# A change to a kernel

A Trainium2 kernel in Tile for eight cores. Each change is traced through the code before it is run; then its result is given, and at the end why.

## The inputs

From the reference program:

~~~python
kernel_name = 'mk_conv_preact_d2_conv_nchw16_9132c0'
~~~

The reference program's inputs, by name, type and shape, before any split over the cores:

~~~text
x: bfloat16 [4, 16, 256, 256]
L0_conv_conv_w: bfloat16 [400, 16, 3, 3]
L0_conv_conv_b: bfloat16 [400]
L1_conv_base_weight: bfloat16 [16, 16, 9, 9]
L1_conv_spline_weight: bfloat16 [16, 16, 9, 9, 8]
L1_conv_spline_scaler: bfloat16 [16, 16, 9, 9]
L1_conv_bias_weight: bfloat16 [16]
~~~

## The kernel

This version passes the check below. Parts that the changes do not touch are left out, as marked.

~~~python
import ml_dtypes
import numpy as np
import concourse.bass as bass
from concourse import libnrt, mybir
BF = mybir.dt.bfloat16
F16 = mybir.dt.float16
F32 = mybir.dt.float32
ALU = mybir.AluOpType
ACT = mybir.ActivationFunctionType
AX = mybir.AxisListType
RING = [0, 1, 2, 3, 5, 6, 7, 8]
U_GROUPS = [
    [(6, 1, 3), (11, 2, 2), (16, 1, 3)],
    [(0, 1, 5), (5, 5, 3)],
    [(20, 1, 5), (9, 5, 3)],
]
PITCH = 260
WROWS = 136
G8 = [list(range(8))]
SEL = 1.0 / 256.0
SHIFT = 60.0
SCALE = float(np.exp(-SHIFT)) * SEL
LIMIT = 140.0
PL = 66 * 256
PLANE = WROWS * PITCH
TW = 488
def input_shard_spec():
    return {"x": (("core_a", "core_b"), None, None, None)}
def _tables():
# ... lines 30 to 46 left out
    tab = np.zeros((8, 128, TW), np.float32)
    hf = p // 64
    f = (p // 16) % 4
    dd = np.array([0, 2, 1, 3])[f]
# ... lines 51 to 54 left out
    for core in range(8):
        h = core & 1
        t = tab[core]
        for k in range(8):
            t[:, k] = 0.5 if k // 2 == core // 2 else 0.0
        m0 = np.where(hf == 0, float(h == 1), 1.0)
        m1 = np.where(hf == 1, float(h == 0), 1.0)
        t[:, 8], t[:, 9] = m0, m1
        t[:, 10], t[:, 11] = g0 * (1 - m0), g0 * (1 - m1)
        t[:, 12], t[:, 13] = gm0 * (1 - m0), gm0 * (1 - m1)
        t[:, 14] = np.where((hf == 0) & (dd == 0) & (h == 0), 0.0, 1.0)
        t[:, 15] = np.where((hf == 1) & (dd == 3) & (h == 1), 0.0, 1.0)
        t[:, 16] = np.where((p // 16) % 2 == 0, float(h == 1), float(h == 0))
        t[:, 17] = 1.5 - f
# ... lines 69 to 88 left out
def kernel(tc, ins, outs):
# ... lines 90 to 92 left out
    bw, sw = ins["L1_conv_base_weight"], ins["L1_conv_spline_weight"]
    sc, bias = ins["L1_conv_spline_scaler"], ins["L1_conv_bias_weight"]
    guard_np, perm_np, tab_np = _tables()
    guard_d = nc.inline_tensor(guard_np, name="guard_tab")
# ... lines 97 to 100 left out
    xwh = nc.dram_tensor("x_halo", [16, 2, 5 * PITCH], BF)
    xw = nc.dram_tensor("xw_groups", [8, 16, 21, PITCH], BF)
    x1d = nc.dram_tensor("x1_rows", [2, 16, 66, 256], BF)
    wspl_d = nc.dram_tensor("w_spline", [2, 4, 16, 144], F16)
    wbase_d = nc.dram_tensor("w_base", [16, 144], F16)
    gath = nc.dram_tensor("gath_rows", [4, 16, 256, 256], BF)
    pid = nc.sync.partition_id()
    h128 = (pid % 2) * 128
    def raw_rows(o, dims):
        src = x[0, :, bass.ds(h128, 128), :]
        return bass.AP(src.tensor, src.offset + o, dims)
    ctx = tc.sbuf_pool(name="const", bufs=1)
    const = ctx.__enter__()
    tab = const.tile([128, TW], F32, name="tab")
    mats = tab[:, 104:488]
    sel = const.tile([128, 2, 32], BF, name="sel")
    bias_p = const.tile([128, 1], F32, name="bias_p")
    bias_b = const.tile([128, 1], BF, name="bias_b")
    w1 = const.tile([128, 384], BF, name="w1")
    w2 = const.tile([128, 128], BF, name="w2")
    xj = const.tile([128, 8, 2, 256], BF, name="xj")
    xc = const.tile([128, 8, 2, 256], BF, name="xc")
    xh = const.tile([32, 256], BF, name="xh")
    xch = const.tile([32, 256], BF, name="xch")
    xct2 = const.tile([128, 2, 16, PITCH], BF, name="xct2")
    xcts = [xct2[:, i] for i in range(2)]
    x1h = const.tile([32, 256], BF, name="x1h")
    st2 = const.tile([128, 8, 6], F32, name="st2")
    wt = const.tile([128, 2, 4, 3, 32], F16, name="wt")
    ws = const.tile([128, 3, 32], F16, name="ws")
    eps1 = const.tile([128, 1], F32, name="eps1")
    okf = const.tile([128, 1], BF, name="okf")
    w1u = const.tile([128, 384], BF, name="w1u")
    w2u = const.tile([128, 128], BF, name="w2u")
    oneb = const.tile([128, 128], BF, name="oneb")
    ident = const.tile([128, 128], BF, name="ident")
    cnt_i = const.tile([1, 1], mybir.dt.int32, name="cnt_i")
    nc.vector.memset(oneb[:], 1.0)
    warm = const.tile([128, 1], F32, name="warm")
# ... lines 140 to 142 left out
    ev = const.tile([128, 8, 2], F32, name="ev")
    coll = tc.collective(replica_groups=G8, shared_outs=[gath[:, :, :, :], ev[:]], sems=len(sgroups) + 1)
    cc = coll.__enter__()
    order = tc.manual_schedule(engines={mybir.EngineType.PE, mybir.EngineType.Pool, mybir.EngineType.SP, mybir.EngineType.DVE, mybir.EngineType.Activation})
    order.__enter__()
    tctx = tc.sbuf_pool(name="t23", bufs=1, reuse_waits="tile")
    tp = tctx.__enter__()
    ynt = tp.tile([128, 4, 512], F32, name="ynt")
    ynx = [[ynt[:, 2 * i + k] for k in range(2)] for i in range(2)]
    fcount = [0]
    x1 = tp.tile([128, 8, 2, 256], BF, name="x1")
    t2 = tp.tile([128, 2, 33, 256], BF, name="t2")
    t3 = tp.tile([128, 32, 256], BF, name="t3")
    ptctx = tc.sbuf_pool(name="s1", bufs=2, reuse_waits="tile")
    s1 = ptctx.__enter__()
    scr = {id(t): [v, 0] for t, v in ((x1, x1[:].rearrange("p a b c -> p (a b c)")), (t2, t2[:].rearrange("p a r w -> p (a r w)")), (t3, t3[:].rearrange("p r w -> p (r w)")))}
    def carve(t, dims, dtype):
        rec = scr[id(t)]
        n = int(np.prod(dims))
        size = n * (2 if dtype == F32 else 1)
        v = rec[0][:, rec[1]:rec[1] + size]
        rec[1] += size + size % 2
        if dtype != BF:
            v = v.bitcast(dtype)
        ax = "abcd"[:len(dims)]
        return v.rearrange(f"p ({' '.join(ax)}) -> p {' '.join(ax)}", **{k: d for k, d in zip(ax, dims)})
    def offsets(t):
        res = []
        for (u0, us, n) in U_GROUPS[t]:
            dy, dx = u0 // 5 - 2, u0 % 5 - 2
            step = 1 if us == 1 else (2 if us == 2 else PITCH)
            res.append((dy, dx, step, n))
        return res
    def load_xt(xt, src, o, pl_, run, eng=None):
        for t in range(3):
            (eng or nc.sync).dma_start(
                xt[32 * t:32 * t + 16, :, :].rearrange("p r w -> p (r w)")[:, 0:run],
                bass.AP(src, o, [[pl_, 16], [1, run]]))
    def load_group(gi, pt=None, xt=None, engs=(nc.sync,)):
        if pt is None:
            pt = s1.tile([128, 3, 16, PITCH], BF, name="pt")
            xt = xcts[gi % 2]
        src, base, plane = xw, gi * (16 * 21 * PITCH) + 2 * PITCH, 21 * PITCH
        load_xt(xt, src, base + 2, plane, 16 * PITCH, engs[-1])
        i = 0
        for t in range(3):
            k0 = 0
            for (dy, dx, step, n) in offsets(t):
                o = base + (dy * PITCH + dx + 2)
                (engs[0] if i < 5 else engs[-1]).dma_start(
                    pt[16 * k0:16 * (k0 + n), t, :, :].rearrange("p r w -> p (r w)"),
                    bass.AP(src, o, [[step, n], [plane, 16], [1, 16 * PITCH]]),
                )
                k0 += n
                i += 1
        return pt, xt
    def load_halo(pv, xv):
        for t in range(3):
            nc.sync.dma_start(xv[32 * t:32 * t + 16], bass.AP(xwh, 2 * PITCH + 2, [[10 * PITCH, 16], [1, 1556]]))
            k0 = 0
            for (dy, dx, step, n) in offsets(t):
                nc.sync.dma_start(
                    pv[t][16 * k0:16 * (k0 + n)],
                    bass.AP(xwh, (2 + dy) * PITCH + dx + 2, [[step, n], [10 * PITCH, 16], [1, 1556]]))
                k0 += n
    def hpair(flat, o):
        return flat[:, o:o + 2600].rearrange("p (s w) -> p s w", s=2)[:, :, 0:256]
    with tc.sbuf_pool(name="init", bufs=1) as ini, tc.psum_pool(name="psi", bufs=1) as psi:
# ... lines 211 to 219 left out
        cs = ini.tile([128, 2], F32, name="cs")
        guard = ini.tile([128, 532], BF, name="guard")
        xo = carve(t2, (16, 256,), BF)
        xt_ = carve(t2, (16, 256,), BF)
        ab = carve(t2, (4096,), BF)
        hl = carve(x1, (5, 256), BF)[0:32]
        ahl = ini.tile([32, 1280], BF, name="ahl")
        aw1 = ini.tile([128, 384], F32, name="aw1")
        aw2 = ini.tile([128, 128], F32, name="aw2")
        st = ini.tile([128, 14, 6], F32, name="st")
        s12 = ini.tile([128, 2], F32, name="s12")
        mxs = ini.tile([128, 2], F32, name="mxs")
        r8 = ini.tile([128, 10], BF, name="r8")
        mv = ini.tile([128, 2], F32, name="mv")
        gs = ini.tile([128, 2, 2], F32, name="gs")
        va = ini.tile([128, 2], F32, name="va")
        sd = ini.tile([128, 2], F32, name="sd")
        rs = ini.tile([128, 2], F32, name="rs")
        nb = ini.tile([128, 2], F32, name="nb")
        hs = ini.tile([32, 2], F32, name="hs")
        vb = ini.tile([128, 2], F32, name="vb")
        nba = ini.tile([128, 1], F32, name="nba")
        vb2 = ini.tile([128, 3], F32, name="vb2")
        bs = ini.tile([128, 3], F32, name="bs")
        bm = ini.tile([128, 1], F32, name="bm")
        flag = ini.tile([128, 1], F32, name="flag")
        xn = carve(t2, (16, PITCH,), BF)
        hn = carve(x1, (5, PITCH), BF)[0:32]
        hm = carve(x1, (4, PITCH), BF)[0:32]
        wn = ini.tile([100, 4, 144], BF, name="wn")
        wr = ini.tile([100, 4, 145], BF, name="wr")
        bn = ini.tile([100, 4, 1], BF, name="bn")
        perm = ini.tile([100, 4, 384], BF, name="perm")
        junk = ini.tile([128, 2048], BF, name="junk")
# ... lines 254 to 263 left out
        for j in range(4):
            for r in range(2):
                p0 = 32 * j + 16 * r
                nc.sync.dma_start(xj[p0:p0 + 16].rearrange("p g q w -> p (g q) w"), raw_rows((2 * j + r) * 256, [[65536, 16], [2048, 16], [1, 256]]))
        nc.gpsimd.dma_start(guard[:], guard_d[:, :])
        nc.gpsimd.dma_start(bn[:], bass.AP(cb, 0, [[1, 100], [100, 4], [1, 1]]))
# ... lines 270 to 274 left out
        nc.gpsimd.memset(aw2[:], 0.0)
        wv = wn[:].rearrange("p i (c k) -> p i k c", k=9)
        rv = wr[:, :, 0:144].rearrange("p i (k c) -> p i k c", k=9)
        for a_, b_, n in ((0, 0, 4), (4, 5, 4), (8, 4, 1)):
            for i in range(4):
                nc.gpsimd.tensor_copy(rv[:, i, a_:a_ + n, :], wv[:, i, b_:b_ + n, :])
        nc.gpsimd.tensor_copy(wr[:, :, 144:145], bn[:])
        nc.gpsimd.memset(xn[:, :, 0:2], 0.0)
        nc.gpsimd.memset(xn[:, :, 258:260], 0.0)
        nc.gpsimd.memset(hn[:], 0.0)
        nc.gpsimd.memset(hm[:], 0.0)
        nc.gpsimd.dma_start(ident[:], ident_d[:, :])
        nc.gpsimd.dma_start(bias_b[:], bass.AP(bias, 0, [[0, 8], [1, 16], [1, 1]]))
        for t in range(3):
            nc.gpsimd.dma_start(xct2[32 * t + 16:32 * t + 18].rearrange("p a r w -> p (a r w)"), ones_d[:, :])
        nc.gpsimd.tensor_copy(sel[:].rearrange("p a b -> p (a b)"), tab[:, 40:104])
        pw1 = psi.tile([128, 384], F32, name="pw1")
        pw2 = psi.tile([128, 128], F32, name="pw2")
        for i in range(4):
            nc.tensor.matmul(pw1[:], lhsT=wr[:, i, 0:128], rhs=perm[:, i, :], start=(i == 0), stop=(i == 3))
        for t in range(3):
            for i in range(4):
                nc.tensor.matmul(pw2[32 * t:32 * t + 17, :], lhsT=wr[:, i, 128:145], rhs=perm[:, i, 128 * t:128 * t + 128], start=(i == 0), stop=(i == 3))
        for k in range(8):
            nc.vector.bn_stats(st[:, k, :], xo[:, 2 * k:2 * k + 2, :].rearrange("p r w -> p (r w)"))
# ... lines 300 to 303 left out
        xt8 = xt_[:, 12:16, :].rearrange("p r w -> p (r w)")
        nc.scalar.activation(junk[:, 0:1024], xt8, ACT.Identity, scale=1.0 / 8192, accum_out=s12[:, 0:1])
        nc.scalar.activation(junk[:, 0:1024], xt8, ACT.Square, scale=float(1.0 / np.sqrt(8192.0)), accum_out=s12[:, 1:2])
        nc.scalar.copy(w1u[:], pw1[:])
# ... lines 308 to 312 left out
        nc.vector.bn_aggr(mv[:], st[:].rearrange("p a b -> p (a b)"))
        nc.vector.scalar_tensor_tensor(mv[:, 1:2], mv[:, 0:1], mv[:, 0:1], mv[:, 1:2], ALU.mult, ALU.add)
        nc.vector.scalar_tensor_tensor(mv[:], mv[:], 0.875, s12[:], ALU.mult, ALU.add)
        pm = psi.tile([128, 2, 2], F32, name="pm")
        nc.tensor.matmul(pm[:, 0, :], lhsT=mats[:, 0:128], rhs=mv[:], start=True, stop=True)
        nc.tensor.matmul(pm[:, 1, :], lhsT=mats[:, 128:256], rhs=mv[:], start=True, stop=True)
        nc.vector.tensor_max(ab[:, 0:2048], ab[:, 0:2048], ab[:, 2048:4096])
        nc.vector.tensor_copy(gs[:], pm[:])
        nc.vector.tensor_mul(va[:], gs[:, :, 0], gs[:, :, 0])
        nc.vector.tensor_sub(va[:], gs[:, :, 1], va[:])
        nc.scalar.activation(sd[:], va[:], ACT.Sqrt, bias=eps1[:])
        nc.scalar.activation(ahl[:], hl[:].rearrange("p r w -> p (r w)"), ACT.Abs)
        nc.vector.reciprocal(rs[:], sd[:])
        nc.vector.scalar_tensor_tensor(nb[:], gs[:, :, 0], -1.0, rs[:], ALU.mult, ALU.mult)
        nc.vector.tensor_mul(hs[:, 0:1], rs[0:32, 1:2], tab[0:32, 16:17])
        nc.vector.tensor_mul(hs[:, 1:2], nb[0:32, 1:2], tab[0:32, 16:17])
        nc.vector.tensor_scalar(xn[:, :, 2:258], xo[:], rs[:, 0:1], nb[:, 0:1], ALU.mult, ALU.add)
        nc.scalar.activation(hm[:, :, 2:258], hl[:, 1:5, :], ACT.Identity, scale=hs[:, 0:1], bias=hs[:, 1:2])
        xns = xn[:].rearrange("p r w -> p (r w)")
        hmf = hm[:].rearrange("p r w -> p (r w)")
        def xw_dst(gi, r0, nr):
            return bass.AP(xw, gi * (16 * 21 * PITCH) + r0 * PITCH, [[21 * PITCH, 16], [1, nr * PITCH]])
        def write_group(gi, heng=nc.sync):
            heng.dma_start(xw_dst(gi, 0, 2), xns[gi - 1:128:8, 14 * PITCH:16 * PITCH] if gi else hmf[0:16, 0:2 * PITCH])
            nc.sync.dma_start(xw_dst(gi, 2, 16), xns[gi:128:8])
            nc.sync.dma_start(xw_dst(gi, 18, 3), xns[gi + 1:128:8, 0:3 * PITCH] if gi < 7 else hmf[16:32, PITCH:4 * PITCH])
        write_group(0, nc.scalar)
        pre = load_group(0, engs=(nc.sync, nc.scalar))
        write_group(1)
        nc.scalar.activation(hn[:, :, 2:258], hl[:], ACT.Identity, scale=rs[0:32, 1:2], bias=nb[0:32, 1:2])
        pre = [pre, load_group(1)]
        write_group(2)
# ... lines 345 to 351 left out
        pv_ = psi.tile([128, 2, 10], F32, name="pv_")
        for i in range(2):
            nc.tensor.matmul(pv_[:, i, 0:8], lhsT=guard[:, 128 * i:128 * i + 128], rhs=r8[:, 0:8], start=True, stop=True)
        nc.vector.tensor_max(ahl[:, 0:640], ahl[:, 0:640], ahl[:, 640:1280])
        nc.vector.tensor_max(ahl[:, 0:320], ahl[:, 0:320], ahl[:, 320:640])
        nc.vector.tensor_reduce(mxs[0:32, 1:2], ahl[:, 0:320], axis=AX.X, op=ALU.max)
        nc.vector.tensor_scalar(r8[0:32, 8:10], guard[0:32, 520:522], mxs[0:32, 1:2], None, ALU.mult)
        for i in range(2):
            nc.tensor.matmul(pv_[:, i, 8:10], lhsT=guard[0:32, 256 + 128 * i:384 + 128 * i], rhs=r8[0:32, 8:10], start=True, stop=True)
        nc.vector.tensor_reduce(vb[:], pv_[:], axis=AX.X, op=ALU.max)
        nc.vector.scalar_tensor_tensor(nba[:], nb[:, 1:2], -1.0, nb[:, 1:2], ALU.mult, ALU.max)
        nc.vector.tensor_scalar(vb[:], vb[:], rs[:, 1:2], nba[:], ALU.mult, ALU.add)
        nc.vector.scalar_tensor_tensor(vb[:, 1:2], guard[:, 527:528], vb[:, 1:2], guard[:, 522:523], ALU.mult, ALU.add)
        bd = psi.tile([128, 8], F32, name="bd")
        nc.vector.tensor_scalar(vb2[:], guard[:, 524:527], vb[:, 1:2], None, ALU.mult)
        for t in range(3):
            nc.tensor.matmul(bd[:, t:t + 1], lhsT=aw1[:, 128 * t:128 * t + 128], rhs=vb[:, 0:1], start=True, stop=True)
        nc.tensor.matmul(bd[:, 4:7], lhsT=aw2[:], rhs=vb2[:], start=True, stop=True)
        nc.vector.tensor_copy(bs[:], bd[:, 4:7])
        nc.vector.tensor_add(bs[:], bs[:], bd[:, 0:3])
        nc.vector.tensor_reduce(bm[:], bs[:], axis=AX.X, op=ALU.max)
        nc.vector.tensor_scalar(okf[:], bm[:], LIMIT, None, ALU.is_le)
        nc.tensor.matmul(bd[:, 3:4], lhsT=oneb[:], rhs=okf[:], start=True, stop=True)
        nc.vector.tensor_scalar(flag[:], bd[:, 3:4], 127.5, None, ALU.is_ge)
        nc.vector.tensor_scalar(w1[:], w1u[:], flag[:], None, ALU.mult)
# ... lines 377 to 380 left out
        nc.vector.tensor_scalar(cs[:, 1:2], nb[:, 1:2], SCALE, None, ALU.mult)
        nc.vector.tensor_scalar(xch[:], hl[:, 2, :], cs[0:32, 0:1], cs[0:32, 1:2], ALU.mult, ALU.add)
        nc.vector.tensor_scalar(xc[:].rearrange("p a b c -> p (a b c)"), xj[:].rearrange("p a b c -> p (a b c)"), cs[:, 0:1], cs[:, 1:2], ALU.mult, ALU.add)
        nc.gpsimd.tensor_tensor(
            prod[:],
# ... lines 386 to 403 left out
        nc.gpsimd.dma_start(bass.AP(wbase_d, 0, [[18, 128], [1, 18]]), bh[:])
        nc.gpsimd.tensor_copy(bias_p[:], bias_b[:])
        nc.gpsimd.tensor_copy(xh[:], hl[:, 2, :])
    scr[id(t3)][1] = 6224
# ... lines 408 to 411 left out
    def prep_load():
        for hf in range(2):
            nc.gpsimd.dma_start(wv_[64 * hf:64 * hf + 64].rearrange("p a o n -> p a (o n)"), bass.AP(wspl_d, 0, [[144, 64], [9216, 2], [1, 144]]))
        nc.gpsimd.dma_start(wb_[:].rearrange("p o n -> p (o n)"), bass.AP(wbase_d, 0, [[0, 8], [144, 16], [1, 144]]))
    def prep_build():
# ... lines 417 to 432 left out
        yield
    def load_t2(hf, par, k0, n, eng=None):
        q = 64 * hf
        o = (32 * hf + k0) * 256 + (16 * PL if par == 0 else 256)
        (eng or nc.sync).dma_start(t2[q:q + 64, par, k0:k0 + n, :].rearrange("p r w -> p (r w)"), bass.AP(x1d, o, [[0, 4], [PL, 16], [1, n * 256]]))
    def load_t3(hf, p0, n):
        for i in range(2):
            q = 64 * hf + 32 * i
            o = (32 * hf + p0) * 256 + (256 if i else 16 * PL)
            nc.sync.dma_start(t3[q:q + 32, p0:p0 + n, :].rearrange("p r w -> p (r w)"), bass.AP(x1d, o, [[256, 2], [PL, 16], [1, n * 256]]))
    with (
        tc.sbuf_pool(name="s1e", bufs=7, reuse_waits="tile") as s1e,
        tc.psum_pool(name="pl", bufs=2, reuse_waits="tile") as pl,
        tc.psum_pool(name="pr", bufs=1, reuse_waits="tile") as pr,
    ):
        def k1_(lg, rp, first, w=w1):
            for t in range(3):
                nc.tensor.matmul(lg[:, t, :], lhsT=w[:, 128 * t:128 * t + 128], rhs=rp, start=first, stop=not first)
        def k2_(lg, rx, first, w=w2, n=18):
            for t in range(3):
                nc.tensor.matmul(lg[:, t, :], lhsT=w[32 * t:32 * t + n, :], rhs=rx[32 * t:32 * t + n], start=first, stop=not first)
        def post(lg, px, share=False):
            e = s1e.tile([128, 3, 512], BF, name="e")
            ex = s1e.tile([128, 3, 512], BF, name="ex")
# ... lines 457 to 468 left out
        def finish_a(num, den, np_, n, xcv):
            y, nx = ynx[fcount[0] % 2]
            fcount[0] += 1
            nc.vector.tensor_scalar(y[:np_, :n], den, SCALE, None, ALU.add)
            nc.vector.tensor_add(nx[:np_, :n], num, xcv)
            return y, nx
        def finish(num, den, np_, n, xcv, xv, dst, eng):
            y, nx = finish_a(num, den, np_, n, xcv)
            nc.vector.reciprocal(y[:np_, :n], y[:np_, :n])
            eng.tensor_mul(nx[:np_, :n], nx[:np_, :n], y[:np_, :n])
            eng.tensor_add(dst, nx[:np_, :n], xv)
        groups = {}
        if True:
# ... lines 482 to 485 left out
            def halo_sel():
                num = pr.tile([128, 512], F32, name="num")
                den = pr.tile([128, 512], F32, name="den")
                for ps, src in ((den, hes[0]), (num, hes[1])):
                    for r in range(2):
                        for t in range(3):
                            nc.tensor.matmul(ps[0:32, 0:256], lhsT=sel[:, r, :], rhs=src[:, t, 256 * r:256 * r + 256], start=(r == 0 and t == 0), stop=(r == 1 and t == 2))
                finish(num[0:32, 0:256], den[0:32, 0:256], 32, 256, xch[:], xh[:], x1h[:], nc.gpsimd)
                nc.gpsimd.dma_start(bass.AP(x1d, 16 * PL, [[PL, 16], [1, 256]]), x1h[0:16, :])
                nc.gpsimd.dma_start(bass.AP(x1d, 65 * 256, [[PL, 16], [1, 256]]), x1h[16:32, :])
# ... lines 496 to 498 left out
            def sel_units(S, half):
                gi, r = S // 2, S % 2
                if r == 0 and half == 0:
                    acc_ps[gi] = (pr.tile([128, 512], F32, name="den"), pr.tile([128, 512], F32, name="num"))
                ps = acc_ps[gi][half]
                for t in range(3):
                    for j in range(4):
                        nc.tensor.matmul(ps[32 * j:32 * j + 32, :], lhsT=sel[:, r, :], rhs=es[4 * S + j][half][:, t, :], start=(r == 0 and t == 0), stop=(r == 1 and t == 2))
                if r == 1 and half == 0:
                    y, nx = ynx[fcount[0] % 2]
                    fcount[0] += 1
                    nc.vector.tensor_scalar(y[:], ps[:], SCALE, None, ALU.add)
                    last[:] = [y, nx]
                    if gi < 7:
                        pend.append([gi, y, nx, 0])
                elif r == 1:
                    if gi < 7:
                        nc.vector.tensor_add(last[1][:], ps[:], fl(xc, gi))
            def fl(v, gi):
                return v[:, gi, :, :].rearrange("p m w -> p (m w)")
            def store_x1(gi):
                for q in range(2):
                    nc.gpsimd.dma_start(bass.AP(x1d, (8 * gi + 4 * q + 1) * 256, [[256, 4], [PL, 32], [1, 256]]), x1[:, gi, q, :])
                for hf, k0, kn in {2: [(0, 0, 9)], 4: [(0, 9, 8)], 6: [(1, 0, 9)]}.get(gi, []):
                    for par in range(2):
                        load_t2(hf, par, k0, kn, nc.gpsimd)
            pend = []
            def finish_step():
# ... lines 527 to 530 left out
                if k < 6:
# ... lines 532 to 534 left out
                    if k == 5:
                        nc.gpsimd.tensor_mul(nx[:], nx[:], y[:])
                        nc.gpsimd.tensor_add(fl(x1, gi), nx[:], fl(xj, gi))
                elif k == 6:
                    it[3] += 1
                else:
                    nc.vector.bn_stats(st2[:, gi, :], fl(x1, gi))
                    store_x1(gi)
                    pend.pop(0)
# ... lines 544 to 548 left out
            for n in range(0, 64, 2):
# ... lines 550 to 553 left out
                if n >= 18:
                    next(builder, None)
                    next(builder, None)
                if r == 0 and j == 0 and 0 < gi < 6:
                    late_writes.append(gi + 2)
                if r == 0 and j == 0 and 0 < gi < 7:
                    groups[gi + 1] = load_group(gi + 1)
                while late_writes:
# ... lines 562 to 564 left out
                if n == 20:
                    lg = pl.tile([128, 3, 512], F32, name="lg")
                    k1_(lg, hp[0], True)
                    k2_(lg, hx, False)
                    hes[:] = post(lg, hp)
                pt, xt = groups[gi]
                ra = slice(2 * j + r, 2 * j + r + 9, 8)
                rb = slice(2 * j + 2 + r, 2 * j + r + 11, 8)
                lga = pl.tile([128, 3, 512], F32, name="lg")
                k1_(lga, pt[:, 0, ra, 0:256], True)
                k2_(lga, xt[:, ra, 0:256], False)
                es[n] = post(lga, pt[:, :, ra, 0:256], True)
                finish_step()
                if n == 62:
                    while pend:
                        finish_step()
                lgb = pl.tile([128, 3, 512], F32, name="lg")
                k2_(lgb, xt[:, rb, 0:256], True)
                k1_(lgb, pt[:, 0, rb, 0:256], False)
                es[n + 1] = post(lgb, pt[:, :, rb, 0:256])
                finish_step()
# ... lines 586 to 589 left out
                if n >= 60:
                    finish_step()
                    if len(pend) and pend[0][3] < 6:
                        finish_step()
            for _ in builder:
# ... lines 595 to 600 left out
            sel_units(15, 1)
            nc.vector.tensor_add(nx[:], num[:], fl(xc, 7))
            for q, eng in enumerate((nc.gpsimd, nc.vector)):
                if q:
                    nc.vector.reciprocal(y[:, qs[q]], y[:, qs[q]])
                eng.tensor_mul(nx[:, qs[q]], nx[:, qs[q]], y[:, qs[q]])
                eng.tensor_add(x1[:, 7, q, :], nx[:, qs[q]], xj[:, 7, q, :])
            nc.vector.bn_stats(st2[:, 7, :], fl(x1, 7))
            store_x1(7)
    ptctx.__exit__(None, None, None)
    okv = nc.values_load(cnt_i[0:1, 0:1], min_val=0, max_val=128)
    order.__exit__(None, None, None)
    with tc.If(okv < 128):
        with (
            tc.sbuf_pool(name="sl", bufs=1) as sp,
            tc.psum_pool(name="slp", bufs=1) as spp,
        ):
            mxd = nc.dram_tensor("slow_max", [128, 512], F32)
            mmd = nc.dram_tensor("slow_max16", [16, 512], F32)
            spt = sp.tile([128, 3, 16, PITCH], BF, name="spt")
            sxt = sp.tile([128, 16, PITCH], BF, name="sxt")
            nc.vector.memset(sxt[:], 1.0)
            def slow_block(rp, rx, px, raw_ap, stores):
                lg = spp.tile([128, 3, 512], F32, name="slg")
                k1_(lg, rp, True, w1u)
                k2_(lg, rx, False, w2u, 17)
                ls = sp.tile([128, 3, 512], F32, name="ls")
                nc.vector.tensor_copy(ls[:], lg[:])
                mx = sp.tile([128, 512], F32, name="smx")
# ... lines 630 to 632 left out
                m8 = sp.tile([16, 8, 512], F32, name="m8")
                nc.sync.dma_start(m8[:], bass.AP(mxd, 0, [[512, 16], [8192, 8], [1, 512]]))
                mm = sp.tile([16, 512], F32, name="mm")
# ... lines 636 to 640 left out
                e = sp.tile([128, 3, 512], BF, name="se")
                ex = sp.tile([128, 3, 512], BF, name="sex")
                nc.scalar.activation(e[:], ls[:], ACT.Exp)
                ec = sp.tile([16, 512], F32, name="sec")
# ... lines 645 to 649 left out
                den = spp.tile([32, 512], F32, name="sden")
                num = spp.tile([32, 512], F32, name="snum")
                for ps, src in ((den, e), (num, ex)):
                    for t in range(3):
                        nc.tensor.matmul(ps[:], lhsT=sel[:, 0, :], rhs=src[:, t, :], start=(t == 0), stop=(t == 2))
                y = sp.tile([16, 512], F32, name="sy")
                nx = sp.tile([16, 512], F32, name="snx")
                raw = sp.tile([16, 2, 256], BF, name="sraw")
                xb = sp.tile([16, 2, 256], BF, name="sxb")
                nc.sync.dma_start(raw[:], raw_ap)
                nc.vector.tensor_add(y[:], den[0:16, :], ec[:])
                nc.vector.reciprocal(y[:], y[:])
                nc.vector.tensor_mul(nx[:].rearrange("p (r w) -> p r w", w=256), ec[:].rearrange("p (r w) -> p r w", w=256), rx[0:16])
                nc.vector.tensor_add(nx[:], nx[:], num[0:16, :])
                nc.vector.tensor_mul(nx[:], nx[:], y[:])
                nc.vector.tensor_add(xb[:].rearrange("p r w -> p (r w)"), nx[:], raw[:].rearrange("p r w -> p (r w)"))
                stores(xb)
            spf = spt[:].rearrange("p t r w -> p t (r w)")
            sxf = sxt[:].rearrange("p r w -> p (r w)")
            load_halo([spf[:, t, 0:1556] for t in range(3)], sxf[:, 0:1556])
            def store_halo(xb):
                nc.sync.dma_start(bass.AP(x1d, 16 * PL, [[PL, 16], [1, 256]]), xb[:, 0, :])
                nc.sync.dma_start(bass.AP(x1d, 65 * 256, [[PL, 16], [1, 256]]), xb[:, 1, :])
            slow_block(hpair(spf[:, 0], 0), hpair(sxf, 0), [hpair(spf[:, t], 0) for t in range(3)], bass.AP(x, 127 * 256, [[65536, 16], [256, 2], [1, 256]]), store_halo)
            with tc.For_i(0, 8, 1) as gi:
                load_group(gi, spt, sxt)
                for j in range(4):
                    for r in range(2):
                        rows = slice(2 * j + r, 2 * j + r + 9, 8)
                        def store(xb, r=r, j=j):
                            nc.sync.dma_start(bass.AP(x1d, gi * 2048 + (r * 16 * PL + (j + 1) * 256), [[PL, 16], [1024, 2], [1, 256]]), xb[:])
                        slow_block(spt[:, 0, rows, 0:256], sxt[:, rows, 0:256], [spt[:, t, rows, 0:256] for t in range(3)],
                                   raw_rows(gi * 4096 + (2 * j + r) * 256, [[65536, 16], [2048, 2], [1, 256]]), store)
            for gi in range(8):
                for q in range(2):
                    nc.sync.dma_start(x1[:, gi, q, :], bass.AP(x1d, (8 * gi + 4 * q + 1) * 256, [[256, 4], [PL, 32], [1, 256]]))
                nc.vector.bn_stats(st2[:, gi, :], x1[:, gi, :, :].rearrange("p m w -> p (m w)"))
            for hf, k0, kn in ((0, 0, 9), (0, 9, 8), (1, 0, 9)):
                for par in range(2):
                    load_t2(hf, par, k0, kn)
    with (
        tc.sbuf_pool(name="s2", bufs=1, reuse_waits="tile") as s2,
        tc.sbuf_pool(name="s2w", bufs=1, reuse_waits="tile") as s2w,
        tc.psum_pool(name="p2", bufs=2) as p2,
        tc.psum_pool(name="p2s", bufs=1) as p2s,
    ):
        todo = [("s", 0), ("t", 1, 1), ("s", 1), ("t", 0, 2), ("t", 1, 2), ("s", 2), ("t", 0, 3), ("t", 1, 3), ("s", 3)]
        for item in todo:
            if item[0] == "s":
                for hf in range(2):
                    load_t3(hf, 8 * item[1], 8)
            else:
                for par in range(2):
                    load_t2(item[1], par, 8 * item[2] + 1, 8)
        mv = s2.tile([128, 2], F32, name="mv2")
        nc.vector.bn_aggr(mv[:], st2[:].rearrange("p a b -> p (a b)"))
        me = s2.tile([128, 2], F32, name="me2")
        nc.vector.tensor_copy(me[:, 0:1], mv[:, 0:1])
        nc.vector.scalar_tensor_tensor(me[:, 1:2], mv[:, 0:1], mv[:, 0:1], mv[:, 1:2], ALU.mult, ALU.add)
        recv = cc.sems[len(sgroups)]
        cc.remote_dma_broadcast_einops(ev[:], me[:], remote_sem=recv, repeat="R p f -> S p R f")
        cc.wait_inc(recv, 16, acquire=[ev[:]])
        pm = p2s.tile([128, 16], F32, name="pm2")
        nc.tensor.matmul(pm[:], lhsT=mats[:, 256:384], rhs=ev[:].rearrange("p r k -> p (r k)"), start=True, stop=True)
        em = s2.tile([128, 2, 8], F32, name="em")
        nc.vector.tensor_mul(em[:], pm[:].rearrange("p (r k) -> p k r", k=2), tab[:, 0:8].unsqueeze(1).to_broadcast([128, 2, 8]))
        gs = s2.tile([128, 2], F32, name="gs2")
        nc.vector.tensor_reduce(gs[:], em[:], axis=AX.X, op=ALU.add)
        va = s2.tile([128, 1], F32, name="va2")
        nc.vector.scalar_tensor_tensor(va[:], gs[:, 0:1], gs[:, 0:1], gs[:, 1:2], ALU.mult, ALU.subtract)
        sd = s2.tile([128, 1], F32, name="sd2")
        nc.scalar.activation(sd[:], va[:], ACT.Sqrt, bias=eps1[:], scale=-1.0)
        nc.scalar.activation(warm[:], sd[:], ACT.Silu)
        rs = s2.tile([128, 1], F32, name="rs2")
        nc.vector.reciprocal(rs[:], sd[:])
        nb = s2.tile([128, 1], F32, name="nb2")
        nc.vector.scalar_tensor_tensor(nb[:], gs[:, 0:1], -1.0, rs[:], ALU.mult, ALU.mult)
        zs = s2.tile([128, 1], F32, name="zs")
        nc.vector.tensor_scalar(zs[:], rs[:], 2.5, None, ALU.mult)
        zb = s2.tile([128, 1], F32, name="zb")
        nc.vector.tensor_scalar(zb[:], nb[:], 2.5, tab[:, 17:18], ALU.mult, ALU.add)
        th = s2.tile([128, 1], F32, name="th")
        nc.vector.tensor_mul(th[:], sd[:], tab[:, 18:19])
        nc.vector.tensor_add(th[:], th[:], gs[:, 0:1])
        NG = 2 + 66 * 258
        gt = s2.tile([128, NG], F16, name="gt")
        gm = s2.tile([128, NG], F16, name="gm")
        sl = xct2[:].rearrange("p a r w -> p (a r w)").bitcast(F16)[:, 0:2 + 32 * 258]
        gv = gt[:, 2:].rearrange("p (r a w) -> p a r w", a=2, w=258)
        mv_ = gm[:, 2:].rearrange("p (r a w) -> p a r w", a=2, w=258)
        sv = sl[:, 2:].rearrange("p (r w) -> p r w", w=258)
        zero = s2.tile([128, 132], F16, name="zero")
        nc.gpsimd.memset(zero[:], 0.0)
        z66 = zero[:].rearrange("p (r k) -> p r k", k=2)
        nc.gpsimd.tensor_scalar(gt[:, 0:2], zero[:, 0:2], tab[:, 19:20], None, ALU.add)
        nc.gpsimd.tensor_scalar(gt[:, 2:].rearrange("p (r w) -> p r w", w=258)[:, :, 256:258], z66, tab[:, 19:20], None, ALU.add)
        nc.gpsimd.tensor_scalar(gm[:, 0:2], zero[:, 0:2], tab[:, 20:21], None, ALU.add)
        nc.gpsimd.tensor_scalar(gm[:, 2:].rearrange("p (r w) -> p r w", w=258)[:, :, 256:258], z66, tab[:, 20:21], None, ALU.add)
        nc.gpsimd.memset(sl[:, 0:2], 0.0)
        nc.gpsimd.memset(sv[:, :, 256:258], 0.0)
        chunks = [(0, 1), (1, 2), (3, 2)] + [(4 * k + 1, 4) for k in range(1, 7)] + [(29, 2), (31, 2)]
        fbuf = {nm: [s2w.tile([128, 2048], F16, name=f"{nm}{i}") for i in range(2)] for nm in ("fa", "fw", "fw2", "fy2")}
        xjf = xj[:].rearrange("p a b c -> p (a b c)").bitcast(F16)
        fbuf["fa"].append(xjf[:, 0:2048])
        fbuf["fw"].append(xjf[:, 2048:4096])
        LAST = len(chunks) - 1
        ft = {}
        CUT = 1536
        def flat(v):
            return v.rearrange("p a r w -> p (a r w)")
        def feat_a(c, between=None, defer=False):
            k0, kn = chunks[c]
            tin = t2[:, :, k0:k0 + kn, :]
            fo = 1024 if c == 0 else 0
            ft[c] = [fbuf[nm][c % len(fbuf[nm])][:, fo:fo + 512 * kn].rearrange("p (a r w) -> p a r w", a=2, w=256) for nm in ("fa", "fw", "fw2", "fy2")]
            a, w, w2q, q = ft[c]
            nc.scalar.activation(a, tin, ACT.Abs, bias=zb[:], scale=zs[:])
            nc.vector.tensor_scalar(a, a, 2.0, None, ALU.subtract)
            if between:
                between()
            ai = a.bitcast(mybir.dt.int16)
            nc.vector.tensor_scalar(ai, ai, 0x7FFF, None, ALU.bitwise_and)
            mk = mv_[:, :, k0:k0 + kn, 0:256]
            nc.vector.tensor_scalar(mk, tin, th[:], None, ALU.is_ge)
            nc.vector.tensor_scalar(w, a, 2.0, 2.0, ALU.min, ALU.subtract)
            if kn == 4:
                wf, qf = flat(w), flat(w2q)
                nc.gpsimd.tensor_mul(qf[:, CUT:], wf[:, CUT:], wf[:, CUT:])
            if not defer:
                feat_q(c, a)
            return lambda: feat_q(c, a)
        def feat_q(c, a):
            nc.vector.tensor_scalar(ft[c][3], a, 1.0, 1.0, ALU.min, ALU.subtract)
        def feat_b(c):
            y2, w, w2q, q = ft[c]
            cut = min(CUT, 512 * chunks[c][1])
            nc.scalar.activation(flat(w2q)[:, :cut], flat(w)[:, :cut], ACT.Square)
            nc.scalar.activation(y2, q, ACT.Square, scale=2.0)
        def feat_c(c, between=None):
            k0, kn = chunks[c]
            go, mo = gv[:, :, k0:k0 + kn, 0:256], mv_[:, :, k0:k0 + kn, 0:256]
            y2, w, w2q, a = ft.pop(c)
            nc.vector.tensor_mul(w2q, w2q, w)
            nc.vector.tensor_mul(y2, y2, a)
            if between:
                between()
            nc.vector.tensor_sub(go, y2, w2q)
            edge = {0: (0, 0, 8, 10, 12), LAST: (1, 32, 9, 11, 13)}.get(c)
            if edge:
                par, row, mc, c0, c1 = edge
                nc.vector.tensor_scalar(gv[:, par, row, 0:256], gv[:, par, row, 0:256], tab[:, mc:mc + 1], tab[:, c0:c0 + 1], ALU.mult, ALU.add)
                nc.vector.tensor_mul(mo, mo, go)
            elif c == 8:
                nc.gpsimd.tensor_mul(mo[:, :, 0:2], mo[:, :, 0:2], go[:, :, 0:2])
                nc.vector.tensor_mul(mo[:, :, 2:4], mo[:, :, 2:4], go[:, :, 2:4])
            else:
                nc.gpsimd.tensor_mul(mo, mo, go)
            if edge:
                nc.vector.tensor_scalar(mv_[:, par, row, 0:256], mv_[:, par, row, 0:256], tab[:, mc:mc + 1], tab[:, c1:c1 + 1], ALU.mult, ALU.add)
        def silu(k):
            nc.scalar.activation(sv[:, 4 * k:4 * k + 4, 0:256], t3[:, 4 * k:4 * k + 4, :], ACT.Silu, bias=nb[:], scale=rs[:])
        def silu_mask(k):
            for kk, row, mc in ((0, 0, 14), (7, 31, 15)):
                if k == kk:
                    nc.vector.tensor_scalar(sv[:, row, 0:256], sv[:, row, 0:256], tab[:, mc:mc + 1], None, ALU.mult)
        def route(arm):
            me = arm.logical % 8
            src = int(arm) % 128
            dst = libnrt.logical_to_physical_core_id(arm.logical - me, arm.node_id_4)
            pa = libnrt.PhysicalAddress.from_phys(dst, node_id=arm.node_id_4)
            mask = libnrt.get_dma_mask_from_physical(src, dst)
            total = 0
            for r_ in range(1, 8):
                s_ = libnrt.logical_to_physical_core_id(arm.logical - me + r_, arm.node_id_4)
                total += bin(libnrt.get_dma_mask_from_physical(s_, dst)).count("1")
            return me, pa, mask, total
        pss, osb = {}, {}
        passes = []
        for fi, src in ((0, gt), (1, gm)):
            for d in range(4):
                for dx in range(3):
                    passes.append((src, wt[:, fi, d, dx, :], d, dx))
            if fi == 0:
                passes += [(sl, ws[:, dx, :], None, dx) for dx in range(3)]
        def pe(k, j0=0, j1=4):
            if j0 == 0 or k == 7:
                pss[k] = [p2.tile([128, 256], F32, name=f"ps{hf}") for hf in range(2)]
                nc.tensor.matmul(pss[k][1][:], lhsT=ident[:], rhs=x1[:, 4 + k // 2, k % 2, :], start=True, stop=False)
            for pi, (src, wv, d, dx) in enumerate(passes):
                for j in range(j0, j1):
                    for hf in range(2):
                        p0 = 64 * hf
                        if d is None:
                            o = 2 + (4 * k + j) * 258 + dx - 1
                        else:
                            o = 2 + (8 * k + 2 * j + d) * 258 + dx - 1
                        nc.tensor.matmul(pss[k][hf][32 * j:32 * j + 32, :], lhsT=wv[p0:p0 + 64, :], rhs=src[p0:p0 + 64, o:o + 256], start=(pi == 0 and hf == 0), stop=(pi == len(passes) - 1))
        def outp(k, half=0):
            g = [i for i, (k0, n, j0, j1) in enumerate(sgroups) if k0 <= k < k0 + n][half]
            k0, n, j0, j1 = sgroups[g]
            if k == k0:
                osb[g] = [xc[:, (2 * g + hf) % 8] for hf in range(2)]
            p = slice(32 * j0, 32 * j1)
            nc.vector.scalar_tensor_tensor(osb[g][0][p, k - k0, :], pss[k][0][p], bias_p[p], x1[p, k // 2, k % 2, :], ALU.add, ALU.add)
            nc.scalar.activation(osb[g][1][p, k - k0, :], pss[k][1][p], ACT.Identity, bias=bias_p[p])
            if k == k0 + n - 1:
                send(g)
        def send(g):
            k0, n, j0, j1 = sgroups[g]
            run = 2048 if j1 - j0 == 4 else 1024
            base = 2048 * k0 + 512 * j0
            rows = lambda t, p0, pn, b0: bass.AP(t, base + 65536 * p0 + 16384 * b0, [[65536, pn], [16384, 4 - b0], [1, run]])
            parts = [(16, 48, 0), (0, 16, 2)]
            for arm in tc.SwitchCoreId([mybir.EngineType.Pool], n=256):
                me, pa, mask, total = route(arm)
                b, h = me // 2, me % 2
                if me == 0:
                    cc.wait_inc(cc.sems[g], 2 * total, acquire=[rows(gath, 0, 64, 0)])
                    continue
                for hf in range(2):
                    row = 128 * h + 64 * hf + 8 * k0 + 2 * j0
                    cc.remote_dma(
                        bass.AP(gath, b * 1048576 + row * 256, [[256, 2 * (j1 - j0)], [65536, 16], [1, 256]]),
                        osb[g][hf][32 * j0:32 * j1, 0:n, :], remote_sem=cc.sems[g], pid=pa.pnc, routing_id=pa.rid, dma_engine_mask=mask)
            for hf in range(2):
                nc.sync.dma_start(
                    bass.AP(out, base + 16384 * hf, [[256, 2 * (j1 - j0)], [65536, 16], [1, 256]]),
                    osb[g][hf][32 * j0:32 * j1, 0, :], cond=(pid == 0))
            for part in parts:
                nc.sync.dma_start(rows(out, *part), rows(gath, *part), cond=(pid == 0))
        with tc.manual_schedule(engines={mybir.EngineType.PE, mybir.EngineType.DVE, mybir.EngineType.Activation, mybir.EngineType.Pool}):
            feat_a(0)
            feat_a(1)
            feat_b(0)
            feat_a(2)
            feat_c(0)
            feat_b(1)
            feat_c(1)
            for k in range(7):
                late = feat_a(k + 3, (lambda: outp(k - 2)) if k >= 2 else None, True)
                feat_b(k + 2)
                silu(k)
                if k == 0:
                    silu_mask(0)
                feat_c(k + 2, late)
                pe(k)
# ... lines 896 to 901 left out
            def mid():
                silu_mask(7)
                outp(6)
            feat_c(10, mid)
            pss7 = pss[7]
            pe(7, 2, 4)
            pss[7], pss7 = pss7, pss[7]
            outp(7, 0)
            pss[7] = pss7
            outp(7, 1)
    coll.__exit__(None, None, None)
# ... lines 913 to 915 left out
~~~

## The check

Each version is built for the chip and then run in the instruction-level simulator with its race detector on. The run must end, and the outputs must be finite and agree with the reference within bounds. A version can fail by a data race, a semaphore race, a deadlock, NaN or inf, wrong values, a read of memory that it has not written, or a refusal by the build. The simulator fills memory that was never written with NaN and refuses most reads of bytes that still belong to an earlier tile. Tile gives a tile its slot at its first write; tiles of one tag take their slots in the order in which the code first writes them, while other ready work may be reordered; a deadlock over slots is found when the kernel is built. The race detector takes semaphore waits and drains, with what follows from them, as order. Queue order serves between TensorE's matmuls and transposes, except in the row-tile case below; on another engine it does not order a compute instruction's write after an earlier compute instruction's read, whatever the distance. It also counts as data races, when nothing orders them, two engines on one PSUM bank and 32-partition quadrant, reads included; two matmuls from different row tiles of one tiling mode into one bank and quadrant; and two Pool instructions in which different Q7 cores both read or both write the same 16 partitions, the cores being counted from each operand's start partition. A wait on an engine's compute instruction covers its earlier compute instructions. Most reads of SBUF or PSUM bytes last written under another tensor's name are refused, padding included.

## Change 1, to the kernel above

~~~diff
--- before.py
+++ after.py
@@ -690,7 +690,7 @@
     with (
         tc.sbuf_pool(name="s2", bufs=1, reuse_waits="tile") as s2,
         tc.sbuf_pool(name="s2w", bufs=1, reuse_waits="tile") as s2w,
-        tc.psum_pool(name="p2", bufs=2) as p2,
+        tc.psum_pool(name="p2", bufs=4) as p2,
         tc.psum_pool(name="p2s", bufs=1) as p2s,
     ):
         todo = [("s", 0), ("t", 1, 1), ("s", 1), ("t", 0, 2), ("t", 1, 2), ("s", 2), ("t", 0, 3), ("t", 1, 3), ("s", 3)]
@@ -754,7 +754,7 @@
         fbuf["fw"].append(xjf[:, 2048:4096])
         LAST = len(chunks) - 1
         ft = {}
-        CUT = 1536
+        CUT = 1280
         def flat(v):
             return v.rearrange("p a r w -> p (a r w)")
         def feat_a(c, between=None, defer=False):
@@ -833,8 +833,8 @@
                 passes += [(sl, ws[:, dx, :], None, dx) for dx in range(3)]
         def pe(k, j0=0, j1=4):
             if j0 == 0 or k == 7:
-                pss[k] = [p2.tile([128, 256], F32, name=f"ps{hf}") for hf in range(2)]
-                nc.tensor.matmul(pss[k][1][:], lhsT=ident[:], rhs=x1[:, 4 + k // 2, k % 2, :], start=True, stop=False)
+                pss[k] = p2.tile([128, 2, 256], F32, name="ps")
+                nc.tensor.matmul(pss[k][:], lhsT=ident[:], rhs=x1[:, k // 2:k // 2 + 5:4, k % 2, :], start=True, stop=False)
             for pi, (src, wv, d, dx) in enumerate(passes):
                 for j in range(j0, j1):
                     for hf in range(2):
@@ -843,15 +843,14 @@
                             o = 2 + (4 * k + j) * 258 + dx - 1
                         else:
                             o = 2 + (8 * k + 2 * j + d) * 258 + dx - 1
-                        nc.tensor.matmul(pss[k][hf][32 * j:32 * j + 32, :], lhsT=wv[p0:p0 + 64, :], rhs=src[p0:p0 + 64, o:o + 256], start=(pi == 0 and hf == 0), stop=(pi == len(passes) - 1))
+                        nc.tensor.matmul(pss[k][32 * j:32 * j + 32, hf, :], lhsT=wv[p0:p0 + 64, :], rhs=src[p0:p0 + 64, o:o + 256], start=False, stop=(pi == len(passes) - 1))
         def outp(k, half=0):
             g = [i for i, (k0, n, j0, j1) in enumerate(sgroups) if k0 <= k < k0 + n][half]
             k0, n, j0, j1 = sgroups[g]
-            if k == k0:
-                osb[g] = [xc[:, (2 * g + hf) % 8] for hf in range(2)]
+            i0 = 2 * g % 8
+            osb[g] = [xc[:, i0 + hf] for hf in range(2)]
             p = slice(32 * j0, 32 * j1)
-            nc.vector.scalar_tensor_tensor(osb[g][0][p, k - k0, :], pss[k][0][p], bias_p[p], x1[p, k // 2, k % 2, :], ALU.add, ALU.add)
-            nc.scalar.activation(osb[g][1][p, k - k0, :], pss[k][1][p], ACT.Identity, bias=bias_p[p])
+            nc.scalar.activation(xc[p, i0:i0 + 2, 0, :], pss[k][p], ACT.Identity, bias=bias_p[p])
             if k == k0 + n - 1:
                 send(g)
         def send(g):
~~~

### Trace

1. The diff, hunk by hunk.
 - Pool `p2`: `bufs` goes from 2 to 4.
 - `CUT`: 1536 becomes 1280, which moves the split of the `w2q` square between Pool and ScalarE.
 - `pe`, tile: two `[128, 256]` F32 tiles, `ps0` and `ps1`, become one `[128, 2, 256]` F32 tile `ps`. The identity matmul now writes both halves and reads `x1[:, k // 2:k // 2 + 5:4, k % 2, :]`.
 - `pe`, pass loop: the output becomes `pss[k][32 * j:32 * j + 32, hf, :]` with `start=False` throughout.
 - `outp`: `osb[g]` is set on each call. One ScalarE activation replaces the DVE `scalar_tensor_tensor` and the ScalarE activation, and it writes `xc[p, i0:i0 + 2, 0, :]`.

2. PSUM space. Before, tags `ps0` and `ps1` of 1024 bytes each were padded to a bank, so 2 tags × 2 buffers took 4 banks. Now `ps` is 2 × 256 × 4 = 2048 bytes, exactly one bank, and 4 buffers take 4 banks. `pm2` in `p2s` adds one, giving 5 of 8. Space closes.

3. Slots of tag `ps`. The calls are `pe(0)` to `pe(6)`, then tile 7 twice, because `k == 7` allocates on each call. Tile 4 needs tile 0's slot. Its reader `outp(0)` is issued inside `feat_a(5, ...)` at trip k = 2, before `pe(4)` at trip 4. At trip 6, `outp(4)` precedes `pe(6)`, which takes tile 2's slot; tile 2 was read at trip 4. The two tiles of k = 7 take the slots of tiles 3 and 4, read at trips 5 and 6. The first call of `pe` for k = 7 lies in left-out lines. No slot cycle shows in the printed lines.

4. Does the identity matmul have legal shapes and read the right rows? For k = 0 the slice is `0:5:4`, indices 0 and 4. For k = 3 it is `1:6:4`, indices 1 and 5. For k = 7 it is `3:8:4`, indices 3 and 7. The rhs is `[128, 2, 256]`, so 512 columns, which is one bank and the limit of a matmul. The old code gave hf 0 `x1[:, k // 2, k % 2, :]` through DVE and hf 1 `x1[:, 4 + k // 2, ...]` through the identity. The indices agree with both, so the residual is added once per half.

5. Accumulation bits. The identity matmul has `start=True` and covers 128 partitions and all 512 columns, so it clears the bank in all four quadrants and sets every bit. The following `start=False` matmuls add. The old hf 0 tile needed its own `start`; that need is gone. In sequence, the arithmetic is right. For k = 7 each tile receives the identity in all quadrants and the passes only in the j range asked for. `outp(7, half)` reads `p = slice(32 * j0, 32 * j1)`, so the remaining quadrants do not matter provided `sgroups`, which is left out, has matching halves.

6. Question: which row tiles write the bank in the pass loop? The line is `lhsT=wv[p0:p0 + 64, :], rhs=src[p0:p0 + 64, o:o + 256]` with `p0 = 64 * hf`. The weights are `wt[:, fi, d, dx, :]` or, in three passes, `ws[:, dx, :]`, 64 rows by 32 columns. With hf = 0 the operands start at partition 0, and with hf = 1 at partition 64. The Trainium skill, on the tensor engine, says that the row position comes from the operands' start partition and the column position from the output's. So hf 0 is row tile 0 and hf 1 is row tile 64 of the same 64 × 32 mode.
 - k = 0, pi = 0, j = 0: hf 0 writes partitions 0 to 31, columns 0 to 255, bytes 0 to 1023 of the bank. The next matmul, hf 1, writes partitions 0 to 31, columns 256 to 511, bytes 1024 to 2047 of the same bank.
 - j = 1 repeats this on partitions 32 to 63, and j = 3 on 96 to 127.
 - pi = 26, the last of 12 + 3 + 12 passes, repeats the same pairing.
 
 Before the change hf 0 went to `pss[k][0]` and hf 1 to `pss[k][1]`, two tiles and so two banks. Now both row tiles share one bank and quadrant, although their columns are disjoint.

7. Does anything order the pair of step 6? Both are TensorE instructions next to each other, with no instruction of another engine between them and no wait. The check accepts queue order between TensorE's matmuls and transposes "except in the row-tile case below". The Trainium skill, on PSUM, says different row tiles cannot access one bank at the same time, that software must keep them apart, and that measured overlaps raise a collision or give silently wrong sums. The guard is by bank and quadrant, so disjoint columns do not help. Tile gives two TensorE instructions queue order only. This pair therefore stays open in every `pe` call, and it follows to a PSUM bank conflict.

8. Does the identity matmul belong to that fault? It uses all 128 rows, a different tiling mode from the 64-row passes, so the named rule of one tiling mode does not rest on it. The fault of step 7 needs only the passes.

9. `CUT`. For kn = 4, Pool squares elements 1280 to 2047 and ScalarE `[:, :1280]`, covering 2048 without gap or overlap. For kn = 2, `cut = min(1280, 1024) = 1024`; for kn = 1 it is 512. In both the Pool branch is skipped and ScalarE covers everything. No hole remains for `feat_c` to read.

10. `outp` shapes and addresses. `i0 = 2 * g % 8` is 0, 2, 4 or 6, so `i0:i0 + 2` stays inside 8. The old `(2 * g + hf) % 8` names the same indices. Output `[p, 2, 256]` matches `pss[k][p]`. ScalarE reads one 2 KiB bank in PSUM, legal, and the bf16 output is in SBUF. The column index is now 0 instead of `k - k0`; it is the same only if each group has n = 1. `sgroups` is left out, though the local store reads only `osb[g][hf][..., 0, :]`.

11. `xc` reuse. Slots repeat after four groups, and `send` reads them by DMA. The writer of both halves is now ScalarE, through the same tile `xc`, whose accesses Tile tracks. The removed DVE read of PSUM takes no explicit wait with it.

12. Weighing. Space, slots, the residual slice, accumulation bits and the `CUT` split close; the group size in step 10 is not shown. Step 7 remains: from the first passes of `pe(0)`, row tiles 0 and 64 write one bank and quadrant back to back with only queue order. It occurs on every schedule and comes before any output is compared. The forecast is a data race by PSUM bank conflict.

Verdict before the run: it fails with a data race (chance of passing: 4 in 100).

### Result

The version failed with a data race.

~~~text
concourse.bass_interp.WorkerRaceCondition: Worker process crashed during simulation: 1 (exit code 1), 2 (exit code 1), 3 (exit code 1), 4 (exit code 1), 5 (exit code 1), 6 (exit code 1), 7 (exit code 1), 8 (exit code 1)
Worker 1 raised bass_rust.PsumBankConflict: PSUM bank conflict (core 0): PE WRITE(ps_2466) and the earlier PE WRITE(ps_2466) both use PSUM bank 0, partitions 0-31, and nothing orders them: the earlier instruction is PE instruction #1625 and engine PE is only synchronized with PE instructions through #1623. PSUM collision: two Tensor Engine matmuls from different row tiles (stationary operands at SBUF partitions 0 and 64, tiling mode 64x32) write the same PSUM bank quadrant (partitions 0-31 and 0-31) without ordering. The PE array runs different row tiles of one tiling mode concurrently; on trn [cut]
Prior Instruction I-2468 :  PE Matmult wait:S[DVE_88]>=382 out=[dt.float32@ps_2466_set:[[512, 32], [1, 256]]] in=[dt.float16@gt_2399_set+1:[[17030, 64], [1, 256]], dt.float16@wt_112_set:[[768, 64], [1, 32]]] start_tensor_calc=False stop_tensor_calc=False tile_size=(64, 32) tile_position=(0, 0) ldweights=False  layer=timed_kernel
Current Instruction I-2469 :  PE Matmult out=[dt.float32@ps_2466_set+256:[[512, 32], [1, 256]]] in=[dt.float16@gt_2399_set+1089921:[[17030, 64], [1, 256]], dt.float16@wt_112_set+49152:[[768, 64], [1, 32]]] start_tensor_calc=False stop_tensor_calc=False tile_size=(64, 32) tile_position=(64, 0) ldweights=False  layer=timed_kernel
Prior Instruction Traceback:
File "kernel.py", line 894, in kernel
pe(k)
File "kernel.py", line 846, in pe
nc.tensor.matmul(pss[k][32 * j:32 * j + 32, hf, :], lhsT=wv[p0:p0 + 64, :], rhs=src[p0:p0 + 64, o:o + 256], start=False, stop=(pi == len(passes) - 1))
~~~

## Trying a fix

Steps 6 and 7 found this fault. I-2468 and I-2469 are its hf 0 and hf 1 matmuls at tile positions (0, 0) and (64, 0), both in `ps_2466`, bank 0, partitions 0-31. A repair must give each half its own bank while one tile keeps the single activation.

~~~diff
--- before.py
+++ after.py
@@ -691,5 +691,5 @@
         tc.sbuf_pool(name="s2", bufs=1, reuse_waits="tile") as s2,
         tc.sbuf_pool(name="s2w", bufs=1, reuse_waits="tile") as s2w,
-        tc.psum_pool(name="p2", bufs=4) as p2,
+        tc.psum_pool(name="p2", bufs=3) as p2,
         tc.psum_pool(name="p2s", bufs=1) as p2s,
     ):
@@ -834,6 +834,8 @@
         def pe(k, j0=0, j1=4):
             if j0 == 0 or k == 7:
-                pss[k] = p2.tile([128, 2, 256], F32, name="ps")
-                nc.tensor.matmul(pss[k][:], lhsT=ident[:], rhs=x1[:, k // 2:k // 2 + 5:4, k % 2, :], start=True, stop=False)
+                pst = p2.tile([128, 2, 512], F32, name="ps")
+                pss[k] = pst[:, :, 0:256]
+                for hf in range(2):
+                    nc.tensor.matmul(pst[:, hf, 0:256], lhsT=ident[:], rhs=x1[:, 4 * hf + k // 2, k % 2, :], start=True, stop=False)
             for pi, (src, wv, d, dx) in enumerate(passes):
                 for j in range(j0, j1):
~~~

Each half starts its own 2 KiB bank, so row tiles 0 and 64 never share one. Two identity matmuls set the bits of both banks before the passes add. Three buffers take 6 banks and `pm2` one, 7 of 8. The activation reads 256 columns from each bank and none of the padding. The printed local store fits only n = 1, so column 0 should hold. Left-out lines leave a small risk of a second fault. Chance of passing: 88 in 100.

The patched version passed the check.

The run confirms that the fault is cured with no added order and that 6 + 1 = 7 banks fit; the patched version was not run on a chip. The patch gives up the fourth buffer and the single 512-column identity matmul. "A repair must give each half its own bank" is too strong: the message faults the pair "without ordering". That n = 1 rests on the left-out `sgroups`, and `CUT` was not tested alone.

## Why change 1 failed

The deciding rule, stated by the check and the Trainium skill's PSUM page, is that matmuls from different row tiles of one mode must not share a bank and quadrant unordered. In the earlier kernel `ps0` and `ps1` had a bank each, which protected the pair. A run on the chip would suffer too: the PSUM page records error 1004 on trn2 for row tiles of one mode at 4 or more columns, and these write 256.

The trace in hindsight. The forecast was right, and steps 6 and 7 decided it. Recounted: 12 + 3 + 12 = 27 passes, last index 26; 2 × 256 × 4 = 2048 bytes; 4 + 1 = 5 banks before the repair, 3 × 2 + 1 = 7 after it. Step 8's distinction holds, since the reported pair contains no identity matmul. Steps 3, 5 and 10 rested in part on left-out lines (the first call of `pe` for k = 7, and `sgroups`). The failing run bears out step 3's finding of no slot cycle, since a deadlock over slots is found when the kernel is built and this version was built and simulated. It does not settle steps 5 and 10, as it stopped at this `pe(k)`; the patched version keeps the same `outp` and `CUT` and passed the simulator, but with each half in its own bank.

To carry over. When two PSUM tiles are merged into one, check the start partitions of the stationary operands that write each half: unordered matmuls from different row tiles of one tiling mode need separate banks or separate 32-partition quadrants, and disjoint columns are not enough.
